# A change to a kernel

A Trainium2 kernel in raw Bass. Each change is traced through the code before it is run; then its result is given, and at the end why.

## The inputs

From the reference program:

~~~python
kernel_name = 'mk_adj_resnorm_d2_adj_r2_43e054'
_drawn_inputs = setup_inputs
def setup_inputs(seed: int=0):
    np.random.seed(seed)
    _w = jnp.asarray
    def _rec_inputs():
        import jax
        import jax.numpy as jnp
        _gk = jax.random.key(seed)
        x = -9.806e-05 + 1 * jax.random.normal(jax.random.fold_in(_gk, 1), (4096, 64), jnp.float32)
        _w = (1.0 + jnp.arange(4096, dtype=jnp.float32)) ** (-0.5)
        _w = _w / _w.mean()
        _pij = jnp.clip(0.00195312 * _w[:, None] * _w[None, :], 0.0, 1.0)
        _a = jax.random.uniform(jax.random.fold_in(_gk, 2), (4096, 4096)) < _pij
        adj = _a.astype(jnp.int32)
        return (x, adj)
    x, adj = _rec_inputs()
    def _L0_gnn_setup():
        import jax, jax.numpy as jnp
        import numpy as np
        ALPHA = 0.2
        NEG_BIG = -9000000000000000.0
        key = jax.random.key(seed)
        k1, k2, k3, k4, k5 = jax.random.split(key, 5)
        N, M, F_in, F_out = (4096, 4096, 64, 64)
        item_embs = jax.random.normal(k1, (N, F_in), dtype=jnp.float32)
        entity_embs = jax.random.normal(k2, (M, F_in), dtype=jnp.float32)
        adj = jax.random.randint(k3, (N, M), 0, 2, dtype=jnp.int32)
        W = jax.random.normal(k4, (F_in, F_out), dtype=jnp.float32)
        a = jax.random.normal(k5, (2 * F_out, 1), dtype=jnp.float32)
        return {'item_embs': item_embs, 'entity_embs': entity_embs, 'adj': adj, 'W': W, 'a': a}
    _L0_gnn_all = _L0_gnn_setup()
    _L0_gnn_in = {k: v for k, v in _L0_gnn_all.items() if k in ('entity_embs', 'W', 'a')}
    del _L0_gnn_all
    def _L1_gnn_setup():
        import jax, jax.numpy as jnp
        import numpy as np
        N = 4096
        F_IN = 64
        F_OUT = 64
        ALPHA = 0.2
        NEG_INF = -9000000000000000.0
        key = jax.random.key(seed)
        k1, k2, k3, k4 = jax.random.split(key, 4)
        h = jax.random.normal(k1, (N, F_IN), dtype=jnp.float32)
        adj = jax.random.randint(k2, (N, N), 0, 2, dtype=jnp.int32)
        W = jax.random.normal(k3, (F_OUT, F_IN), dtype=jnp.float32) * (1.0 / np.sqrt(F_IN))
        a = jax.random.normal(k4, (2 * F_OUT,), dtype=jnp.float32) * (1.0 / np.sqrt(2 * F_OUT))
        return {'h': h, 'adj': adj, 'W': W, 'a': a}
    _L1_gnn_all = _L1_gnn_setup()
    _L1_gnn_in = {k: v for k, v in _L1_gnn_all.items() if k in ('W', 'a')}
    del _L1_gnn_all
    return {'x': x, 'adj': adj, 'L0_gnn_entity_embs': _L0_gnn_in['entity_embs'], 'L0_gnn_W': _L0_gnn_in['W'], 'L0_gnn_a': _L0_gnn_in['a'], 'L1_gnn_W': _L1_gnn_in['W'], 'L1_gnn_a': _L1_gnn_in['a']}
def setup_inputs(seed=0):
    import zlib
    import numpy as np
    out = dict(_drawn_inputs(seed))
    spreads = {}
    factors = {}
    for name, (base, spread) in spreads.items():
        noise = np.random.default_rng([zlib.crc32(name.encode()), seed]).standard_normal(out[name].shape)
        drawn = base * np.exp(spread * noise) if base else spread * noise
        out[name] = jnp.asarray(drawn.astype(out[name].dtype))
    for name, factor in factors.items():
        out[name] = (out[name] * factor).astype(out[name].dtype)
    return out
~~~

## The kernel

This version passes the check below.

~~~python
from contextlib import ExitStack
import concourse.bass as bass
from concourse import mybir
ALU = mybir.AluOpType
ACT = mybir.ActivationFunctionType
AX = mybir.AxisListType
F32 = mybir.dt.float32
BF16 = mybir.dt.bfloat16
I32 = mybir.dt.int32
U8 = mybir.dt.uint8
P = 128
SLOPE = 0.2
EPS = 1e-5
SHRINK = 2.0 ** -40
BIG = 2.0 ** 60
def two_attention_layers(nc, x, adj, e, eT, xT, w0T, a0, w1, w1T, a1, out):
    N, F = x.shape
    T = N // P
    GT = 8
    G = T // GT
    GW = GT * P
    H = N // 2
    BANK = 512
    VW = F + 1
    SIX = 6
    LEAD = GT // 2 * SIX
    with ExitStack() as ctx:
        def sb(name, shape, dt):
            return ctx.enter_context(nc.sbuf_tensor(name, shape, dt))
        def sem(name):
            return ctx.enter_context(nc.semaphore(name))
        absent = sb("absent", [P, 2 * GT, N], BF16)
        edges = sb("edges", [P, 2, H], I32)
        d_row = sb("d_row", [P, N], F32)
        s_row = sb("s_row", [P, 2, GW], F32)
        probs = sb("probs", [P, 2, GW], F32)
        nodes = sb("nodes", [P, T, F], F32)
        values = sb("values", [P, T, VW], F32)
        unused = sb("unused", [P, H], U8)
        u_rows = sb("u_rows", [P, GW], BF16)
        attended = sb("attended", [P, GT, VW], F32)
        tmp_a = sb("tmp_a", [P, GT, F], F32)
        tmp_b = sb("tmp_b", [P, GT, F], F32)
        ident = sb("ident", [P, P], F32)
        ident_b = sb("ident_b", [P, P], BF16)
        minus_big = sb("minus_big", [P, P], BF16)
        ones = sb("ones", [P, P], F32)
        ones_b = sb("ones_b", [P, P], BF16)
        value_sum = sb("value_sum", [P, VW], F32)
        d_col = sb("d_col", [P, T], F32)
        nd8_col = sb("nd8_col", [P, T], F32)
        s_col = sb("s_col", [P, T], F32)
        s8_col = sb("s8_col", [P, T], F32)
        s2_col = sb("s2_col", [P, T], F32)
        low = sb("low", [P, 2, GT], F32)
        lowest = sb("lowest", [P, GT], F32)
        empty = sb("empty", [P, 2, GT], F32)
        mz = sb("mz", [P, 6, GT], F32)
        u_parts = sb("u_parts", [P, GT, 3], BF16)
        dens = sb("dens", [P, 2, GT], F32)
        stats = sb("stats", [P, 4, GT], F32)
        half_neg = sb("half_neg", [P, GT], F32)
        w0T_sb = sb("w0T_sb", [F, F], F32)
        w1_sb = sb("w1_sb", [F, F], F32)
        a_sb = sb("a_sb", [F, 2, 2], F32)
        a_rep = tmp_a[0:F, 0:4, :].rearrange("f (l h) c -> f l (h c)", l=2)
        w_rep = sb("w_rep", [F, 2, P], F32)
        w_src = sb("w_src", [F, 2], F32)
        into1 = sb("into1", [F, F + 2], F32)
        turned = probs[0:F, :, 0:BANK]
        work = [ctx.enter_context(nc.psum_tensor(f"work{i}", [P, GW], F32)) for i in range(2)]
        acc = ctx.enter_context(nc.psum_tensor("acc", [P, 2, BANK], F32))
        misc = ctx.enter_context(nc.psum_tensor("misc", [P, 2, BANK], F32))
        eT_sb = absent[0:F, GT:GT + 2, :].rearrange("p a b -> p (a b)").bitcast(F32)
        xT_sb = absent[0:F, GT + 2:GT + 4, :].rearrange("p a b -> p (a b)").bitcast(F32)
        weights_in = sem("weights_in")
        nodes_in = sem("nodes_in")
        columns_in = sem("columns_in")
        chunk_in = [sem("chunk_in0"), sem("chunk_in1")]
        chunk_masked = sem("chunk_masked")
        consts_made = sem("consts_made")
        ones_made = sem("ones_made")
        reps_made = sem("reps_made")
        weights_done = sem("weights_done")
        weights_kept = sem("weights_kept")
        turned_done = sem("turned_done")
        turned_kept = sem("turned_kept")
        node_done = sem("node_done")
        node_kept = sem("node_kept")
        sum_done = sem("sum_done")
        sum_kept = sem("sum_kept")
        cols_made = sem("cols_made")
        row_low = sem("row_low")
        lowest_made = sem("lowest_made")
        pool_step = sem("pool_step")
        parts_made = sem("parts_made")
        diag_made = sem("diag_made")
        spread_done = sem("spread_done")
        spread_kept = sem("spread_kept")
        rows_done = sem("rows_done")
        rows_kept = sem("rows_kept")
        filled = sem("filled")
        scored = sem("scored")
        exped = sem("exped")
        used = sem("used")
        acc_kept = sem("acc_kept")
        den_made = sem("den_made")
        neg_made = sem("neg_made")
        neg_exped = sem("neg_exped")
        y_made = sem("y_made")
        mean_made = sem("mean_made")
        square_made = sem("square_made")
        var_made = sem("var_made")
        normed = sem("normed")
        stored = sem("stored")
        block = ctx.enter_context(nc.Block())
        def by_tile(a):
            return a.rearrange("(t p) f -> p t f", p=P)
        @block.sync
        def _(sp):
            for to, frm in ((w0T_sb[:, :], w0T), (w1_sb[:, :], w1), (into1[:, 0:F], w1T),
                            (a_sb[:, 0, :], a0), (a_sb[:, 1, :], a1)):
                sp.dma_start(to, frm).then_inc(weights_in, 16)
            sp.dma_start(eT_sb, eT).then_inc(columns_in, 16)
            sp.dma_start(xT_sb, xT).then_inc(columns_in, 16)
            def load_tile(layer, t, first):
                for half in range(2):
                    if not first:
                        sp.wait_ge(chunk_masked, 2 * T * layer + 2 * t + half - 1)
                    sp.dma_start(edges[:, half, :],
                                 adj[bass.ds(t * P, P), half * H:(half + 1) * H]
                                 ).then_inc(chunk_in[half], 16)
            load_tile(0, 0, True)
            sp.dma_start(nodes[:, :, :], by_tile(x)).then_inc(nodes_in, 16)
            sp.dma_start(values[:, :, 0:F], by_tile(e)).then_inc(nodes_in, 16)
            with sp.Fori(1, T) as t:
                load_tile(0, t, False)
            with sp.Fori(0, T) as t:
                load_tile(1, t, False)
            for g in range(G):
                sp.wait_ge(normed, G + g + 1)
                sp.dma_start(by_tile(out)[:, g * GT:(g + 1) * GT, :],
                             nodes[:, g * GT:(g + 1) * GT, :]).then_inc(stored, 16)
            sp.wait_ge(stored, 16 * G)
        @block.gpsimd
        def _(pool):
            steps = [0]
            def mine(ins):
                steps[0] += 1
                ins.then_inc(pool_step, 1)
                pool.wait_ge(pool_step, steps[0])
            mine(pool.memset(ident[:, :], 0.0))
            mine(pool.affine_select(out=ident[:, :], in_=ident[:, :], compare_op=ALU.not_equal,
                                    fill=1.0, base=0, pattern=[[-1, P]], channel_multiplier=1))
            mine(pool.tensor_copy(ident_b[:, :], ident[:, :]))
            mine(pool.tensor_scalar(minus_big[:, :], ident[:, :], -BIG, None, ALU.mult))
            pool.memset(half_neg[:, :], -0.5).then_inc(consts_made, 1)
            def columns(layer):
                pool.wait_ge(node_kept, 8 * (layer + 1))
                mine(pool.tensor_scalar(nd8_col[:, :], d_col[:, :], -(1 - SLOPE), None, ALU.mult))
                mine(pool.tensor_scalar(s8_col[:, :], s_col[:, :], 1 - SLOPE, None, ALU.mult))
                pool.tensor_scalar(s2_col[:, :], s_col[:, :], SLOPE, None,
                                   ALU.mult).then_inc(cols_made, 1)
                pool.wait_ge(cols_made, layer + 1)
            def diagonal(layer, g):
                n = layer * G + g
                if n >= 2:
                    pool.wait_ge(scored, T * (n - 1))
                pool.tensor_tensor(
                    s_row[:, n % 2, :].rearrange("p (k q) -> p k q", k=GT),
                    ident[:, :].unsqueeze(1).to_broadcast([P, GT, P]),
                    s8_col[:, g * GT:(g + 1) * GT].unsqueeze(2).to_broadcast([P, GT, P]),
                    ALU.mult).then_inc(diag_made, 1)
            def guard(layer, g):
                n = layer * G + g
                cols = slice(g * GT, (g + 1) * GT)
                pool.wait_ge(lowest_made, n + 1)
                mine(pool.tensor_scalar(empty[:, n % 2, :], lowest[:, :], 0.5, None, ALU.is_gt))
                mine(pool.tensor_scalar(mz[:, 0, :], lowest[:, :], -1.0 / SHRINK, None, ALU.mult))
                mine(pool.tensor_tensor(mz[:, 1, :], mz[:, 0, :], s_col[:, cols], ALU.add))
                mine(pool.tensor_scalar(mz[:, 2, :], mz[:, 1, :], 0.0, SLOPE, ALU.min, ALU.mult))
                mine(pool.tensor_scalar(mz[:, 3, :], mz[:, 1, :], 0.0, None, ALU.max))
                mine(pool.tensor_tensor(mz[:, 4, :], mz[:, 2, :], mz[:, 3, :], ALU.add))
                mine(pool.tensor_tensor(mz[:, 5, :], s2_col[:, cols], mz[:, 4, :], ALU.subtract))
                if n >= 1:
                    pool.wait_ge(rows_done, n)
                mine(pool.tensor_copy(u_parts[:, :, 0], mz[:, 5, :]))
                mine(pool.tensor_tensor(mz[:, 0, :], mz[:, 5, :], u_parts[:, :, 0], ALU.subtract))
                mine(pool.tensor_copy(u_parts[:, :, 1], mz[:, 0, :]))
                mine(pool.tensor_tensor(mz[:, 1, :], mz[:, 0, :], u_parts[:, :, 1], ALU.subtract))
                pool.tensor_copy(u_parts[:, :, 2], mz[:, 1, :]).then_inc(parts_made, 1)
                pool.wait_ge(parts_made, n + 1)
            def wide(column):
                return column.unsqueeze(2).to_broadcast([P, GT, F])
            def finish(layer, g):
                n = layer * G + g
                here = nodes[:, g * GT:(g + 1) * GT, :]
                pool.wait_ge(acc_kept, n + 1)
                if n == 0:
                    pool.wait_ge(nodes_in, 32)
                pool.wait_ge(sum_kept, layer + 1)
                mine(pool.tensor_tensor(
                    tmp_a[:, :, :], value_sum[:, 0:F].unsqueeze(1).to_broadcast([P, GT, F]),
                    wide(empty[:, n % 2, :]), ALU.mult))
                mine(pool.tensor_tensor(tmp_b[:, :, :], attended[:, :, 0:F], tmp_a[:, :, :], ALU.add))
                pool.wait_ge(den_made, 2 * (n + 1))
                mine(pool.tensor_tensor(tmp_a[:, :, :], tmp_b[:, :, :], wide(dens[:, 1, :]), ALU.mult))
                h, other = tmp_a, tmp_b
                if layer == 0:
                    mine(pool.tensor_tensor(tmp_b[:, :, :], tmp_a[:, :, :], here, ALU.add))
                    h, other = tmp_b, tmp_a
                pool.tensor_scalar(other[:, :, :], h[:, :, :], 0.0, None, ALU.min).then_inc(neg_made, 1)
                mine(pool.tensor_scalar(h[:, :, :], h[:, :, :], 0.0, -1.0, ALU.max, ALU.add))
                pool.wait_ge(neg_exped, n + 1)
                mine(pool.tensor_tensor(h[:, :, :], h[:, :, :], other[:, :, :], ALU.add))
                pool.tensor_tensor(here, here, h[:, :, :], ALU.add).then_inc(y_made, 1)
                pool.wait_ge(mean_made, n + 1)
                mine(pool.tensor_scalar(stats[:, 1, :], stats[:, 0, :], 1.0 / F, None, ALU.mult))
                mine(pool.tensor_tensor(here, here, wide(stats[:, 1, :]), ALU.subtract))
                pool.tensor_tensor(tmp_a[:, :, :], here, here, ALU.mult).then_inc(square_made, 1)
                pool.wait_ge(var_made, n + 1)
                mine(pool.tensor_scalar(stats[:, 3, :], stats[:, 2, :], 1.0 / F, EPS, ALU.mult, ALU.add))
                mine(pool.tensor_tensor(stats[:, 1, :], stats[:, 3, :], half_neg[:, :], ALU.pow))
                pool.tensor_tensor(here, here, wide(stats[:, 1, :]), ALU.mult).then_inc(normed, 1)
            for layer in range(2):
                columns(layer)
                diagonal(layer, 0)
                guard(layer, 0)
                for g in range(G):
                    if g + 1 < G:
                        diagonal(layer, g + 1)
                    if g > 0:
                        finish(layer, g - 1)
                    if g + 1 < G:
                        guard(layer, g + 1)
                finish(layer, G - 1)
        @block.scalar
        def _(act):
            def mask_chunk(layer, t, k, half):
                act.wait_ge(chunk_in[half], 16 * T * layer + 16 * (t + 1))
                nc.scalar.activation(absent[:, k, half * H:(half + 1) * H], edges[:, half, :],
                                     ACT.Relu, bias=1.0, scale=-1.0).then_inc(chunk_masked, 1)
            def exp_step(layer, g, jt, slot, wait_used):
                act.wait_ge(scored, (layer * G + g) * T + jt + 1)
                step_used = (layer * G + g) * T + jt - 1
                if wait_used:
                    act.wait_ge(used, step_used)
                nc.scalar.activation(probs[:, slot, :], work[slot][:, :], ACT.Exp,
                                     bias=d_col[:, bass.ds(jt, 1)]).then_inc(exped, 1)
            def keep_node(layer):
                for c in range(T // 4):
                    tiles = slice(4 * c, 4 * c + 4)
                    act.wait_ge(node_done, 8 * layer + c + 1)
                    if layer == 0:
                        nc.scalar.copy(d_col[:, tiles], acc[:, c % 2, 0:4])
                        nc.scalar.copy(s_col[:, tiles], acc[:, c % 2, 4:8])
                    else:
                        got = acc[:, c % 2, 0:4 * (F + 2)].rearrange("p (t f) -> p t f", t=4)
                        nc.scalar.copy(values[:, tiles, 0:F], got[:, :, 0:F])
                        nc.scalar.copy(d_col[:, tiles], got[:, :, F])
                        nc.scalar.copy(s_col[:, tiles], got[:, :, F + 1])
                    nc.scalar.mul(d_row[:, c * BANK:(c + 1) * BANK], work[c % 2][:, 0:BANK],
                                  -SHRINK).then_inc(node_kept, 1)
            def keep_spread(n):
                act.wait_ge(spread_done, n + 1)
                nc.scalar.copy(s_row[:, n % 2, :], misc[:, :, :].rearrange("p a b -> p (a b)")
                               ).then_inc(spread_kept, 1)
            def keep_rows(n):
                act.wait_ge(rows_done, n + 1)
                at = 32 * (n % 2)
                nc.scalar.copy(u_rows[at:at + 3, :], misc[0:3, :, :].rearrange("p a b -> p (a b)")
                               ).then_inc(rows_kept, 1)
            def keep_sum(layer):
                act.wait_ge(sum_done, layer + 1)
                nc.scalar.copy(value_sum[:, :], misc[:, 0, 0:VW]).then_inc(sum_kept, 1)
            def keep_acc(n):
                act.wait_ge(used, T * (n + 1))
                nc.scalar.copy(attended[:, :, :].rearrange("p (a k) f -> p a (k f)", a=2),
                               acc[:, :, 0:4 * VW]).then_inc(acc_kept, 1)
            def exp_neg(layer, g):
                n = layer * G + g
                act.wait_ge(neg_made, n + 1)
                it = tmp_a if layer == 0 else tmp_b
                nc.scalar.activation(it[:, :, :], it[:, :, :], ACT.Exp).then_inc(neg_exped, 1)
            def group(layer, g):
                n = layer * G + g
                nxt = n + 1
                incoming = nxt < 2 * G
                nlayer, ng = nxt // G, nxt % G
                if incoming and nxt >= 2:
                    act.wait_ge(filled, T * (nxt - 1))
                def six(q, first):
                    for i in range(SIX):
                        exp_step(layer, g, q * SIX + i, i % 2, n > 0 or not first or i > 1)
                        if first and i == 0 and g > 0:
                            keep_acc(n - 1)
                        if incoming and i < 4:
                            k = q * 2 + i // 2
                            mask_chunk(nlayer, k + ng * GT, k + (nxt % 2) * GT, i % 2)
                six(0, True)
                with act.Fori(1, GT // 2) as q:
                    six(q, False)
                if g > 0:
                    exp_neg(layer, g - 1)
                if g + 1 < G:
                    keep_spread(n + 1)
                with act.Fori(LEAD // 2, T // 2) as q:
                    for i in range(2):
                        exp_step(layer, g, q * 2 + i, i, True)
                if g + 1 < G:
                    keep_rows(n + 1)
            keep_node(0)
            with act.Fori(0, GT) as k:
                for half in range(2):
                    mask_chunk(0, k, k, half)
            for layer in range(2):
                if layer == 1:
                    keep_node(1)
                keep_sum(layer)
                keep_spread(layer * G)
                keep_rows(layer * G)
                for g in range(G):
                    group(layer, g)
                keep_acc(layer * G + G - 1)
                exp_neg(layer, G - 1)
        @block.vector
        def _(dve):
            dve.memset(ones[:, :], 1.0).then_inc(ones_made, 1)
            dve.memset(ones_b[:, :], 1.0).then_inc(ones_made, 1)
            dve.wait_ge(ones_made, 2)
            dve.wait_ge(weights_in, 16 * 5)
            for layer in range(2):
                dve.tensor_scalar(a_rep[:, layer, :], ones[0:F, :], a_sb[:, layer, 1:2], None,
                                  ALU.mult).then_inc(reps_made, 1)
            dve.wait_ge(weights_done, 1)
            dve.tensor_copy(w_rep[:, 0, :], misc[0:F, 0, 0:P])
            dve.tensor_copy(w_rep[:, 1, :], misc[0:F, 0, P:2 * P])
            dve.tensor_copy(into1[:, F:F + 1], misc[0:F, 0, P:P + 1])
            dve.tensor_copy(into1[:, F + 1:F + 2], misc[0:F, 0, 2 * P + 1:2 * P + 2])
            dve.tensor_copy(w_src[:, 0:1], misc[0:F, 0, 2 * P:2 * P + 1]).then_inc(weights_kept, 1)
            dve.wait_ge(nodes_in, 32)
            dve.memset(values[:, :, F:F + 1], 1.0).then_inc(ones_made, 1)
            def lowest_of_chunk(layer, g, k, half):
                n = layer * G + g
                c = 2 * (n * GT + k) + half
                dve.wait_ge(chunk_masked, c + 1)
                if c > 0:
                    dve.wait_ge(row_low, c)
                dve.tensor_tensor_reduce(
                    out=unused[:, :], in0=absent[:, (n % 2) * GT + k, half * H:(half + 1) * H],
                    in1=d_row[:, half * H:(half + 1) * H], scale=1.0, scalar=BIG,
                    op0=ALU.add, op1=ALU.min,
                    accum_out=low[:, half, k:k + 1]).then_inc(row_low, 1)
            def lowest_of_group(layer, g):
                n = layer * G + g
                dve.wait_ge(row_low, 2 * GT * (n + 1))
                dve.tensor_tensor(lowest[:, :], low[:, 0, :], low[:, 1, :],
                                  ALU.min).then_inc(lowest_made, 1)
            def score_step(layer, g, jt):
                n = layer * G + g
                step = n * T + jt
                dve.wait_ge(filled, step + 1)
                dve.scalar_tensor_tensor(out=work[jt % 2][:, :], in0=s_row[:, n % 2, :],
                                         scalar=nd8_col[:, jt:jt + 1], in1=work[jt % 2][:, :],
                                         op0=ALU.max, op1=ALU.add).then_inc(scored, 1)
            def denominator(layer, g):
                n = layer * G + g
                dve.wait_ge(acc_kept, n + 1)
                dve.scalar_tensor_tensor(out=dens[:, 0, :], in0=empty[:, n % 2, :], scalar=float(N),
                                         in1=attended[:, :, F], op0=ALU.mult,
                                         op1=ALU.add).then_inc(den_made, 1)
                dve.wait_ge(den_made, 2 * n + 1)
                dve.reciprocal(dens[:, 1, :], dens[:, 0, :]).then_inc(den_made, 1)
            def row_sums(layer, g, second):
                n = layer * G + g
                if not second:
                    dve.wait_ge(y_made, n + 1)
                    dve.tensor_reduce(stats[:, 0, :], nodes[:, g * GT:(g + 1) * GT, :], AX.X,
                                      ALU.add).then_inc(mean_made, 1)
                else:
                    dve.wait_ge(square_made, n + 1)
                    dve.tensor_reduce(stats[:, 2, :], tmp_a[:, :, :], AX.X,
                                      ALU.add).then_inc(var_made, 1)
            def turn_nodes():
                for c in range(T // 4):
                    dve.wait_ge(turned_done, c + 1)
                    dve.tensor_copy(turned[:, c % 2, :],
                                    misc[0:F, c % 2, :]).then_inc(turned_kept, 1)
            for layer in range(2):
                if layer == 1:
                    turn_nodes()
                dve.wait_ge(node_kept, 8 * (layer + 1))
                for k in range(GT):
                    for half in range(2):
                        lowest_of_chunk(layer, 0, k, half)
                lowest_of_group(layer, 0)
                dve.wait_ge(cols_made, layer + 1)
                for g in range(G):
                    dve.wait_ge(spread_kept, layer * G + g + 1)
                    for jt in range(T):
                        score_step(layer, g, jt)
                        if g > 0 and jt == 6:
                            denominator(layer, g - 1)
                        if g > 0 and jt == 27:
                            row_sums(layer, g - 1, False)
                        if g > 0 and jt == 30:
                            row_sums(layer, g - 1, True)
                        i = jt - 2
                        if g + 1 < G and 0 <= i < LEAD and i % 3 < 2:
                            lowest_of_chunk(layer, g + 1, i // 3, i % 3)
                        if g + 1 < G and i == LEAD:
                            lowest_of_group(layer, g + 1)
                denominator(layer, G - 1)
                row_sums(layer, G - 1, False)
                row_sums(layer, G - 1, True)
        @block.tensor
        def _(pe):
            pe.wait_ge(ones_made, 2)
            pe.wait_ge(weights_in, 16 * 5)
            pe.wait_ge(reps_made, 2)
            pe.matmul(misc[0:F, 0, 0:P], w0T_sb[:, :], a_rep[:, 0, :], start=True, stop=True)
            pe.matmul(misc[0:F, 0, P:2 * P], w1_sb[:, :], a_rep[:, 1, :], start=True, stop=True)
            pe.matmul(misc[0:F, 0, 2 * P:2 * P + 1], w0T_sb[:, :], a_sb[:, 0, 0:1],
                      start=True, stop=True)
            pe.matmul(misc[0:F, 0, 2 * P + 1:2 * P + 2], w1_sb[:, :], a_sb[:, 1, 0:1],
                      start=True, stop=True).then_inc(weights_done, 1)
            pe.wait_ge(weights_kept, 1)
            pe.wait_ge(columns_in, 32)
            def node0():
                for c in range(T // 4):
                    if c >= 2:
                        pe.wait_ge(node_kept, c - 1)
                    pe.matmul(work[c % 2][:, 0:BANK], w_rep[:, 0, :],
                              eT_sb[:, c * BANK:(c + 1) * BANK], start=True, stop=True)
                    for i in range(4):
                        t = 4 * c + i
                        pe.matmul(acc[:, c % 2, i:i + 1], eT_sb[:, t * P:(t + 1) * P],
                                  w_rep[:, 0, 0:1], start=True, stop=True)
                        last = pe.matmul(acc[:, c % 2, 4 + i:5 + i], xT_sb[:, t * P:(t + 1) * P],
                                         w_src[:, 0:1], start=True, stop=True)
                    last.then_inc(node_done, 1)
            def node1():
                pe.wait_ge(consts_made, 1)
                pe.wait_ge(acc_kept, G)
                for c in range(T // 4):
                    pe.wait_ge(normed, c // 2 + 1)
                    if c >= 2:
                        pe.wait_ge(turned_kept, c - 1)
                    for i in range(4):
                        last = pe.transpose(misc[0:F, c % 2, i * P:(i + 1) * P],
                                            nodes[:, 4 * c + i, :], ident[:, :])
                    last.then_inc(turned_done, 1)
                    pe.wait_ge(turned_kept, c + 1)
                    if c >= 2:
                        pe.wait_ge(node_kept, 8 + c - 1)
                    pe.matmul(work[c % 2][:, 0:BANK], w_rep[:, 1, :], turned[:, c % 2, :],
                              start=True, stop=True)
                    for i in range(4):
                        last = pe.matmul(acc[:, c % 2, i * (F + 2):(i + 1) * (F + 2)],
                                         turned[:, c % 2, i * P:(i + 1) * P], into1[:, :],
                                         start=True, stop=True)
                    last.then_inc(node_done, 1)
            def sum_values(layer):
                pe.wait_ge(node_kept, 8 * (layer + 1))
                pe.wait_ge(ones_made, 3)
                for t in range(T):
                    last = pe.matmul(misc[:, 0, 0:VW], ones[:, :], values[:, t, :],
                                     start=(t == 0), stop=(t == T - 1))
                last.then_inc(sum_done, 1)
                pe.wait_ge(sum_kept, layer + 1)
            def spread(n):
                pe.wait_ge(diag_made, n + 1)
                if n % G > 0:
                    pe.wait_ge(rows_kept, n)
                for b in range(2):
                    last = pe.matmul(misc[:, b, :], ones[:, :],
                                     s_row[:, n % 2, b * BANK:(b + 1) * BANK],
                                     start=True, stop=True)
                last.then_inc(spread_done, 1)
            def rows(n):
                pe.wait_ge(parts_made, n + 1)
                pe.wait_ge(spread_kept, n + 1)
                for k in range(GT):
                    last = pe.matmul(misc[0:3, k // 4, (k % 4) * P:(k % 4 + 1) * P],
                                     u_parts[:, k, :], ident_b[:, :], start=True, stop=True)
                last.then_inc(rows_done, 1)
                pe.wait_ge(rows_kept, n + 1)
            def fill(n, jt, slot, fresh):
                if not fresh:
                    pe.wait_ge(exped, n * T + jt - 1)
                at = 32 * (n % 2)
                for b in range(2):
                    cols = slice(b * BANK, (b + 1) * BANK)
                    pe.matmul(work[slot][:, cols], ones_b[at:at + 3, :], u_rows[at:at + 3, cols],
                              start=True, stop=False)
                    for k in range(4 * b, 4 * b + 4):
                        last = pe.matmul(work[slot][:, k * P:(k + 1) * P],
                                         absent[:, (n % 2) * GT + k, bass.ds(jt * P, P)],
                                         minus_big[:, :], start=False, stop=(k % 4 == 3))
                last.then_inc(filled, 1)
            def use(n, jt, slot, first):
                pe.wait_ge(exped, n * T + jt + 1)
                for k in range(GT):
                    last = pe.matmul(acc[:, k // 4, (k % 4) * VW:(k % 4 + 1) * VW],
                                     probs[:, slot, k * P:(k + 1) * P],
                                     values[:, bass.ds(jt, 1), :].rearrange("p a f -> p (a f)"),
                                     start=(first and k % 4 == 0), stop=False,
                                     skip_group_check=True)
                last.then_inc(used, 1)
            node0()
            for layer in range(2):
                if layer == 1:
                    node1()
                sum_values(layer)
                spread(layer * G)
                rows(layer * G)
                for g in range(G):
                    n = layer * G + g
                    for jt in range(2):
                        fill(n, jt, jt, n == 0)
                        if g > 0:
                            use(n - 1, T - 2 + jt, jt, False)
                    if g > 0:
                        pe.wait_ge(acc_kept, n)
                    for jt in range(2, 4):
                        fill(n, jt, jt % 2, False)
                        use(n, jt - 2, jt % 2, jt == 2)
                    with pe.Fori(2, LEAD // 2) as q:
                        for i in range(2):
                            fill(n, q * 2 + i, i, False)
                            use(n, q * 2 + i - 2, i, False)
                    if g + 1 < G:
                        spread(n + 1)
                    with pe.Fori(LEAD // 2, T // 2) as q:
                        for i in range(2):
                            fill(n, q * 2 + i, i, False)
                            use(n, q * 2 + i - 2, i, False)
                    if g + 1 < G:
                        rows(n + 1)
                for jt in range(T - 2, T):
                    use(layer * G + G - 1, jt, jt % 2, False)
def kernel(x, adj, L0_gnn_entity_embs, L0_gnn_W, L0_gnn_a, L1_gnn_W, L1_gnn_a):
    import numpy as _np
    import concourse.bacc as _bacc
    from concourse import mybir as _mybir
    from concourse.bass_utils import run_bass_kernel_spmd as _run
    nc = _bacc.Bacc("TRN2", target_bir_lowering=False, num_devices=1)
    x, e = _np.asarray(x), _np.asarray(L0_gnn_entity_embs)
    w0, w1 = _np.asarray(L0_gnn_W), _np.asarray(L1_gnn_W)
    given = {
        "x": x, "adj": _np.asarray(adj), "e": e,
        "eT": e.T, "xT": x.T,
        "w0T": w0.T, "a0": _np.asarray(L0_gnn_a).reshape(2, -1).T,
        "w1": w1, "w1T": w1.T, "a1": _np.asarray(L1_gnn_a).reshape(2, -1).T,
    }
    arrays, args = {}, []
    for name, a in given.items():
        a = _np.ascontiguousarray(a)
        arrays[f"in_{name}_dram"] = a
        args.append(nc.dram_tensor(f"in_{name}_dram", a.shape, _mybir.dt.from_np(a.dtype),
                                   kind="ExternalInput").ap())
    out = nc.dram_tensor("out_dram", x.shape, _mybir.dt.from_np(x.dtype), kind="ExternalOutput").ap()
    two_attention_layers(nc, *args, out)
    return _run(nc, [arrays], core_ids=[0]).results[0]["out_dram"]
~~~

## The check

Each version is built for the chip and then run in the instruction-level simulator with its race detector on. The run must end, and the outputs must be finite and agree with the reference within bounds. A version can fail by a data race, a semaphore race, a deadlock, NaN or inf, wrong values, a read of memory that it has not written, or a refusal by the build. The simulator fills memory that was never written with NaN and refuses most reads of bytes that still belong to an earlier tile.

## Change 1, to the kernel above

~~~diff
--- before.py
+++ after.py
@@ -36,16 +36,18 @@
         probs = sb("probs", [P, 2, GW], F32)
         nodes = sb("nodes", [P, T, F], F32)
         values = sb("values", [P, T, VW], F32)
+        values_now = sb("values_now", [P, 2, VW], F32)
         unused = sb("unused", [P, H], U8)
         u_rows = sb("u_rows", [P, GW], BF16)
         attended = sb("attended", [P, GT, VW], F32)
-        tmp_a = sb("tmp_a", [P, GT, F], F32)
-        tmp_b = sb("tmp_b", [P, GT, F], F32)
+        tmp = sb("tmp", [P, 2, GT, F], F32)
+        tmp_a, tmp_b = tmp[:, 0, :, :], tmp[:, 1, :, :]
+        acc_sb = tmp[0:VW, :, :, :].rearrange("p a k f -> p (a k f)")
         ident = sb("ident", [P, P], F32)
         ident_b = sb("ident_b", [P, P], BF16)
         minus_big = sb("minus_big", [P, P], BF16)
         ones = sb("ones", [P, P], F32)
-        ones_b = sb("ones_b", [P, P], BF16)
+        pick = sb("pick", [P, 2, P], BF16)
         value_sum = sb("value_sum", [P, VW], F32)
         d_col = sb("d_col", [P, T], F32)
         nd8_col = sb("nd8_col", [P, T], F32)
@@ -60,9 +62,8 @@
         dens = sb("dens", [P, 2, GT], F32)
         stats = sb("stats", [P, 4, GT], F32)
         half_neg = sb("half_neg", [P, GT], F32)
-        w0T_sb = sb("w0T_sb", [F, F], F32)
-        w1_sb = sb("w1_sb", [F, F], F32)
-        a_sb = sb("a_sb", [F, 2, 2], F32)
+        w0T_sb, w1_sb = tmp_b[0:F, 0, :], tmp_b[0:F, 1, :]
+        a_sb = tmp_b[0:F, 2, 0:4].rearrange("f (l c) -> f l c", l=2)
         a_rep = tmp_a[0:F, 0:4, :].rearrange("f (l h) c -> f l (h c)", l=2)
         w_rep = sb("w_rep", [F, 2, P], F32)
         w_src = sb("w_src", [F, 2], F32)
@@ -104,6 +105,8 @@
         exped = sem("exped")
         used = sem("used")
         acc_kept = sem("acc_kept")
+        acc_turned = sem("acc_turned")
+        attended_made = sem("attended_made")
         den_made = sem("den_made")
         neg_made = sem("neg_made")
         neg_exped = sem("neg_exped")
@@ -118,7 +121,7 @@
             return a.rearrange("(t p) f -> p t f", p=P)
         @block.sync
         def _(sp):
-            for to, frm in ((w0T_sb[:, :], w0T), (w1_sb[:, :], w1), (into1[:, 0:F], w1T),
+            for to, frm in ((w0T_sb, w0T), (w1_sb, w1), (into1[:, 0:F], w1T),
                             (a_sb[:, 0, :], a0), (a_sb[:, 1, :], a1)):
                 sp.dma_start(to, frm).then_inc(weights_in, 16)
             sp.dma_start(eT_sb, eT).then_inc(columns_in, 16)
@@ -195,7 +198,7 @@
             def finish(layer, g):
                 n = layer * G + g
                 here = nodes[:, g * GT:(g + 1) * GT, :]
-                pool.wait_ge(acc_kept, n + 1)
+                pool.wait_ge(attended_made, n + 1)
                 if n == 0:
                     pool.wait_ge(nodes_in, 32)
                 pool.wait_ge(sum_kept, layer + 1)
@@ -245,6 +248,8 @@
                 step_used = (layer * G + g) * T + jt - 1
                 if wait_used:
                     act.wait_ge(used, step_used)
+                nc.scalar.copy(values_now[:, slot, :],
+                               values[:, bass.ds(jt, 1), :].rearrange("p a f -> p (a f)"))
                 nc.scalar.activation(probs[:, slot, :], work[slot][:, :], ACT.Exp,
                                      bias=d_col[:, bass.ds(jt, 1)]).then_inc(exped, 1)
             def keep_node(layer):
@@ -275,8 +280,14 @@
                 nc.scalar.copy(value_sum[:, :], misc[:, 0, 0:VW]).then_inc(sum_kept, 1)
             def keep_acc(n):
                 act.wait_ge(used, T * (n + 1))
+                if n > 0:
+                    act.wait_ge(normed, n)
+                nc.scalar.copy(acc_sb, acc[0:VW, :, :].rearrange("p a b -> p (a b)")
+                               ).then_inc(acc_kept, 1)
+            def keep_attended(n):
+                act.wait_ge(acc_turned, n + 1)
                 nc.scalar.copy(attended[:, :, :].rearrange("p (a k) f -> p a (k f)", a=2),
-                               acc[:, :, 0:4 * VW]).then_inc(acc_kept, 1)
+                               misc[:, :, 0:4 * VW]).then_inc(attended_made, 1)
             def exp_neg(layer, g):
                 n = layer * G + g
                 act.wait_ge(neg_made, n + 1)
@@ -294,6 +305,8 @@
                         exp_step(layer, g, q * SIX + i, i % 2, n > 0 or not first or i > 1)
                         if first and i == 0 and g > 0:
                             keep_acc(n - 1)
+                        if first and i == 4 and g > 0:
+                            keep_attended(n - 1)
                         if incoming and i < 4:
                             k = q * 2 + i // 2
                             mask_chunk(nlayer, k + ng * GT, k + (nxt % 2) * GT, i % 2)
@@ -322,12 +335,16 @@
                 for g in range(G):
                     group(layer, g)
                 keep_acc(layer * G + G - 1)
+                keep_attended(layer * G + G - 1)
                 exp_neg(layer, G - 1)
         @block.vector
         def _(dve):
             dve.memset(ones[:, :], 1.0).then_inc(ones_made, 1)
-            dve.memset(ones_b[:, :], 1.0).then_inc(ones_made, 1)
-            dve.wait_ge(ones_made, 2)
+            dve.memset(pick[:, :, :], 0.0).then_inc(ones_made, 1)
+            dve.memset(u_rows[:, :], 0.0).then_inc(ones_made, 1)
+            dve.wait_ge(ones_made, 3)
+            dve.memset(pick[0:3, 0, :], 1.0).then_inc(ones_made, 1)
+            dve.memset(pick[32:35, 1, :], 1.0).then_inc(ones_made, 1)
             dve.wait_ge(weights_in, 16 * 5)
             for layer in range(2):
                 dve.tensor_scalar(a_rep[:, layer, :], ones[0:F, :], a_sb[:, layer, 1:2], None,
@@ -365,7 +382,7 @@
                                          op0=ALU.max, op1=ALU.add).then_inc(scored, 1)
             def denominator(layer, g):
                 n = layer * G + g
-                dve.wait_ge(acc_kept, n + 1)
+                dve.wait_ge(attended_made, n + 1)
                 dve.scalar_tensor_tensor(out=dens[:, 0, :], in0=empty[:, n % 2, :], scalar=float(N),
                                          in1=attended[:, :, F], op0=ALU.mult,
                                          op1=ALU.add).then_inc(den_made, 1)
@@ -415,14 +432,14 @@
                 row_sums(layer, G - 1, True)
         @block.tensor
         def _(pe):
-            pe.wait_ge(ones_made, 2)
+            pe.wait_ge(ones_made, 5)
             pe.wait_ge(weights_in, 16 * 5)
             pe.wait_ge(reps_made, 2)
-            pe.matmul(misc[0:F, 0, 0:P], w0T_sb[:, :], a_rep[:, 0, :], start=True, stop=True)
-            pe.matmul(misc[0:F, 0, P:2 * P], w1_sb[:, :], a_rep[:, 1, :], start=True, stop=True)
-            pe.matmul(misc[0:F, 0, 2 * P:2 * P + 1], w0T_sb[:, :], a_sb[:, 0, 0:1],
+            pe.matmul(misc[0:F, 0, 0:P], w0T_sb, a_rep[:, 0, :], start=True, stop=True)
+            pe.matmul(misc[0:F, 0, P:2 * P], w1_sb, a_rep[:, 1, :], start=True, stop=True)
+            pe.matmul(misc[0:F, 0, 2 * P:2 * P + 1], w0T_sb, a_sb[:, 0, 0:1],
                       start=True, stop=True)
-            pe.matmul(misc[0:F, 0, 2 * P + 1:2 * P + 2], w1_sb[:, :], a_sb[:, 1, 0:1],
+            pe.matmul(misc[0:F, 0, 2 * P + 1:2 * P + 2], w1_sb, a_sb[:, 1, 0:1],
                       start=True, stop=True).then_inc(weights_done, 1)
             pe.wait_ge(weights_kept, 1)
             pe.wait_ge(columns_in, 32)
@@ -441,7 +458,6 @@
                     last.then_inc(node_done, 1)
             def node1():
                 pe.wait_ge(consts_made, 1)
-                pe.wait_ge(acc_kept, G)
                 for c in range(T // 4):
                     pe.wait_ge(normed, c // 2 + 1)
                     if c >= 2:
@@ -462,7 +478,7 @@
                     last.then_inc(node_done, 1)
             def sum_values(layer):
                 pe.wait_ge(node_kept, 8 * (layer + 1))
-                pe.wait_ge(ones_made, 3)
+                pe.wait_ge(ones_made, 6)
                 for t in range(T):
                     last = pe.matmul(misc[:, 0, 0:VW], ones[:, :], values[:, t, :],
                                      start=(t == 0), stop=(t == T - 1))
@@ -470,8 +486,8 @@
                 pe.wait_ge(sum_kept, layer + 1)
             def spread(n):
                 pe.wait_ge(diag_made, n + 1)
-                if n % G > 0:
-                    pe.wait_ge(rows_kept, n)
+                if n % G >= 2:
+                    pe.wait_ge(attended_made, n - 1)
                 for b in range(2):
                     last = pe.matmul(misc[:, b, :], ones[:, :],
                                      s_row[:, n % 2, b * BANK:(b + 1) * BANK],
@@ -488,10 +504,9 @@
             def fill(n, jt, slot, fresh):
                 if not fresh:
                     pe.wait_ge(exped, n * T + jt - 1)
-                at = 32 * (n % 2)
                 for b in range(2):
                     cols = slice(b * BANK, (b + 1) * BANK)
-                    pe.matmul(work[slot][:, cols], ones_b[at:at + 3, :], u_rows[at:at + 3, cols],
+                    pe.matmul(work[slot][:, cols], pick[:, n % 2, :], u_rows[:, cols],
                               start=True, stop=False)
                     for k in range(4 * b, 4 * b + 4):
                         last = pe.matmul(work[slot][:, k * P:(k + 1) * P],
@@ -500,13 +515,17 @@
                 last.then_inc(filled, 1)
             def use(n, jt, slot, first):
                 pe.wait_ge(exped, n * T + jt + 1)
+                for b in range(2):
+                    last = pe.matmul(acc[0:VW, b, :], values_now[:, slot, :],
+                                     probs[:, slot, b * BANK:(b + 1) * BANK],
+                                     start=first, stop=False, skip_group_check=True)
+                last.then_inc(used, 1)
+            def turn_acc(n):
+                pe.wait_ge(acc_kept, n + 1)
                 for k in range(GT):
-                    last = pe.matmul(acc[:, k // 4, (k % 4) * VW:(k % 4 + 1) * VW],
-                                     probs[:, slot, k * P:(k + 1) * P],
-                                     values[:, bass.ds(jt, 1), :].rearrange("p a f -> p (a f)"),
-                                     start=(first and k % 4 == 0), stop=False,
-                                     skip_group_check=True)
-                last.then_inc(used, 1)
+                    last = pe.transpose(misc[:, k // 4, (k % 4) * VW:(k % 4 + 1) * VW],
+                                        acc_sb[:, k * P:(k + 1) * P], ident[0:VW, 0:VW])
+                last.then_inc(acc_turned, 1)
             node0()
             for layer in range(2):
                 if layer == 1:
@@ -525,6 +544,8 @@
                     for jt in range(2, 4):
                         fill(n, jt, jt % 2, False)
                         use(n, jt - 2, jt % 2, jt == 2)
+                    if g > 0:
+                        turn_acc(n - 1)
                     with pe.Fori(2, LEAD // 2) as q:
                         for i in range(2):
                             fill(n, q * 2 + i, i, False)
@@ -539,6 +560,7 @@
                         rows(n + 1)
                 for jt in range(T - 2, T):
                     use(layer * G + G - 1, jt, jt % 2, False)
+                turn_acc(layer * G + G - 1)
 def kernel(x, adj, L0_gnn_entity_embs, L0_gnn_W, L0_gnn_a, L1_gnn_W, L1_gnn_a):
     import numpy as _np
     import concourse.bacc as _bacc
~~~

### Trace

1. The diff in order.
- Buffers: adds `values_now` [P,2,65]. `tmp` [P,2,8,64] replaces `tmp_a` and `tmp_b`, which become views of it. `acc_sb` is a [65,1024] view of `tmp`. `pick` replaces `ones_b`. `w0T_sb`, `w1_sb` and `a_sb` become views of `tmp_b`.
- Semaphores: adds `acc_turned` and `attended_made`.
- `finish` and `denominator` wait on `attended_made` instead of `acc_kept`.
- `exp_step`: adds a copy into `values_now[slot]`.
- `keep_acc`: copies acc into `acc_sb` after a wait on `normed`. `keep_attended`: new, copies misc into `attended`.
- Vector: memsets `pick` and `u_rows`; the `ones_made` counts move to 5 and 6.
- `node1`: drops `pe.wait_ge(acc_kept, G)`.
- `spread`: swaps a `rows_kept` wait for `attended_made`.
- `fill`: contracts over 128 partitions. `use`: output transposed. `turn_acc`: new, writes misc.

2. SBUF space, in bytes per partition. Large buffers: 131072 + 16384 + 16384 + 8192 + 8192 + 8192 + 8320 = 196736. Then `values_now` 520, `unused` 2048, `u_rows` 2048, `attended` 2080, `tmp` 4096, giving 207528. The `ident`, `ident_b`, `minus_big`, `ones` and `pick` buffers add 2048, giving 209576. `value_sum` 260, five column buffers 640, small statistics 624, and `w_rep`, `w_src`, `into1` 1296 give 212396. The Trainium skill's SBUF page gives about 208 KiB usable, 212992. Rounding to 32 bytes adds 116, for 212512, so the total fits.

3. Can the weight views in `tmp_b` be overwritten early? The first later writer is `keep_acc(0)`. It follows uses that follow `node0`, and `node0` comes after the PE weight matmuls and `weights_kept`. `a_rep` covers tmp_a's rows 0:4, disjoint from tmp_b. This closes.

4. Is `values_now[slot]` safe? For jt, `act.wait_ge(used, step_used)` with n*T+jt-1 means use jt-2 is finished. For n=0, jt=0 and 1 the slots are fresh. The copy has no increment of its own, but it precedes the activation on ScalarE, a strict FIFO queue; `exped` from that activation then releases `use`. The source column F comes from the Vector memset, which increments `ones_made` to 6; PE waits for 6 in `sum_values`, and ScalarE waits on `sum_done`. The node columns follow `nodes_in` through the same chain. In layer 1, ScalarE writes values before `node_kept` and comes back through `sum_done`.

5. `use` shapes: stationary [128,65], moving [128,512], output `acc[0:65, b, :]`, one bank each. `start=first` opens each bank once per group. The next group's first use is after `pe.wait_ge(acc_kept, n)`. Legal and ordered.

6. Does full-height `fill` read rows being rewritten? `fill(n)` reads all of `u_rows`, while `keep_rows(n+1)` writes the other three rows. That copy waits for `rows_done`, whose matmuls follow every `fill(n, ·)` on PE, and PE matmuls complete in program order; PE then waits for `rows_kept`. The rest of `u_rows` is memset to zero, and `pick` is zero outside 0:3 or 32:35, so no NaN enters. The memset starts at partitions 0 and 32 follow `ones_made` 3. Closed.

7. Deadlock in group n at g>0. ScalarE does exp 0, then `keep_acc(n-1)` waits `used` T*n (met by PE's two leading uses) and `normed` n-1, met by finish(n-2) in the preceding group. PE then passes `acc_kept`, does fills 2 and 3 with uses 0 and 1, and `turn_acc(n-1)`. ScalarE's exp 4 needs fill 4, after `turn_acc`; then `keep_attended` waits `acc_turned`, already given. Vector's `denominator` at jt 6 needs only that. No cycle.

8. `tmp` reuse: Pool's `finish(n-1)` waits `attended_made`, which follows the transposes that read `acc_sb`. The next `keep_acc` waits `normed`, after Pool and Vector finish with tmp. Identity: `spread` waits `diag_made`, and Pool wrote `ident` earlier with waits between.

9. misc within a layer: in a group with g>0, `turn_acc(n-1)` follows `rows(n)`, which ends with `pe.wait_ge(rows_kept, n + 1)`, so the previous reader is done. Then `spread(n+1)` waits `attended_made` of n, meaning `keep_attended(n-1)` has read misc. For n%G==1 no `turn_acc` ran in that group, and the dropped `rows_kept` wait duplicated the one inside `rows`. Closed.

10. misc across layers: what separates `turn_acc(3)` from `node1`? At the end of layer 0, PE runs `turn_acc(3)`: it waits `acc_kept` 4, writes misc columns 0:260 of both banks and increments `acc_turned` to 4. ScalarE then runs `act.wait_ge(acc_turned, n + 1)` and reads `misc[:, :, 0:4 * VW]`.
PE meanwhile enters `node1`. `consts_made` is long met. At c=0, `pe.wait_ge(normed, c // 2 + 1)` asks for 1, and finish(0) ended in group 1; `keep_acc(3)` itself waited for `normed` 3. `if c >= 2` skips the `turned_kept` wait. So PE at once issues `pe.transpose(misc[0:F, c % 2, i * P:(i + 1) * P], ...)` into bank 0, partitions 0:64, columns 0:512.

11. Could another chain order that write behind `keep_attended(3)`? Only `attended_made` 4 marks its end. Its waiters are Pool's `finish(3)` and Vector's `denominator(3)`. Pool's result is `normed` 4, awaited by PE only at c=6. Vector's result reaches PE through `turned_kept` 1, awaited after the c=0 transposes. Thus c=1 and later are covered, while c=0 is not. The removed `acc_kept` wait would not have covered the new misc read either; `turn_acc` already holds its acc part.

12. Effect: a ScalarE read and TensorE writes share bank 0, quadrants 0 and 1, unordered. The Trainium skill's PSUM page says TensorE write against ScalarE read on one bank and quadrant collides, and the hardware does not arbitrate. Attended values for group 3 could also be overwritten, but the unordered pair exists on every schedule.

13. The space, rings, `tmp` sharing and waits inside a layer hold. The deciding fault is the c=0 transpose of `node1` against `keep_attended(3)` on misc bank 0. The race detector is expected to report it before any output comparison.

Verdict before the run: it fails with a data race (chance of passing: 4 in 100).

### Result

The version failed with a data race.

~~~text
PsumBankConflict: PSUM bank conflict (core 0): Activation READ(misc) and the earlier PE WRITE(misc) both use PSUM bank 6, partitions 0-31, and nothing orders them: the earlier instruction is PE instruction #1720 and engine Activation is only synchronized with PE instructions through #1716.
Prior Instruction I-5281 :  PE Matmult out=[dt.float32@misc_set+384:[[1024, 64], [1, 128]]] in=[dt.float32@ident_set:[[128, 128], [1, 128]], dt.float32@nodes_set+192:[[2048, 128], [1, 64]]] start_tensor_calc=True stop_tensor_calc=True is_transpose=True tile_size=(128, 64) tile_position=(0, 0)  update:S[turned_done]++1
Current Instruction I-1665 : ACT TensorCopy wait:S[acc_turned]>=4 out=[dt.float32@attended_set:[[520, 128], [1, 520]]] in=[dt.float32@misc_set:[[1024, 128], [512, 2], [1, 260]]]  update:S[attended_made]++1
~~~

## Trying a fix

Steps 10 to 12 found this. The Activation read waiting for `acc_turned` 4 is `keep_attended(3)`. PE's I-5281 is a `node1` transpose, c=0, i=3 (`misc` offset 384), in bank 6. The repair needs `attended_made` 4 awaited before `node1` first writes `misc`.

~~~diff
--- before.py
+++ after.py
@@ -459,4 +459,5 @@
             def node1():
                 pe.wait_ge(consts_made, 1)
+                pe.wait_ge(attended_made, G)
                 for c in range(T // 4):
                     pe.wait_ge(normed, c // 2 + 1)
~~~

`attended_made` reaches 4 only when `keep_attended(3)` ends, so every `node1` transpose follows its read of both banks. No cycle arises: `turn_acc(3)` is issued before this wait, and ScalarE needs only `acc_turned` 4. The fifth increment needs `acc_turned` 5, later on PE, so the count is safe. No space is added. Layer 1's waits repeat layer 0's pattern; what remains is a fault in its tail or wrong values hidden by the early stop. Chance of passing: 90 in 100.

The patched version passed the check.

The run confirms that the patched version passes the simulator's check; it was not run on a chip. The patch cures the fault: PE's first write to misc in `node1` now follows the end of `keep_attended(3)`. It gives up only the overlap of the c=0 transposes with that copy, and keeps the whole change. The same wait after `turn_acc(layer * G + G - 1)` would serve too.

## Why change 1 failed

The deciding rule is in the message and the Trainium skill's PSUM page: different engines must not use one PSUM bank and quadrant together. In the original kernel `keep_acc` read acc, guarded by `pe.wait_ge(acc_kept, G)`, and misc's last reader had ended by `rows_kept`.

A chip is exposed too: the PSUM page reports an error and wrong data when such accesses coincide (this kernel on a chip: not run).

The trace in hindsight. Steps 10 and 11 decided it, with the pair of engines and the bank that the message reports. Step 5 is false in "The next group's first use is after `pe.wait_ge(acc_kept, n)`": for n=4, g is 0 and that wait is skipped; the `acc_kept` 4 wait inside `turn_acc(3)` covers it. Step 11 is too narrow in "Only `attended_made` 4 marks its end": `exp_neg(0, 3)` follows on ScalarE's FIFO and raises `neg_exped` to 4, though that reaches PE no sooner than `turned_kept` 1 (through Pool's `y_made` 4 and Vector), awaited after the c=0 transposes. Step 9's "For n%G==1 no `turn_acc` ran in that group" holds only when n is the argument of `spread(n)`, which is issued in the group with g=0; the group with g=1 does run `turn_acc`. Step 7's "in the preceding group" misses n=5, where `finish(3)` runs at the end of layer 0, before group 4. The pass of the patched version settles in the simulator that the waits within a layer hold.

To carry over. When a change adds an access to a shared PSUM tensor, check that it is ordered against every access by another engine to the same bank and quadrant, reads included, above all the first one after a layer boundary, where guards like `if c >= 2` skip the waits.
